# A change to a kernel

A Trainium2 kernel in raw Bass. Each change is traced through the code before it is run; then its result is given, and at the end why.

## The inputs

From the reference program:

~~~python
kernel_name = 'mk_prb_d2_jaxref_r8_78e25d'
~~~

The reference program's inputs, by name, type and shape:

~~~text
L0_attn_x: float32 [8, 256, 256]
L0_attn_Wq: float32 [256, 256]
L0_attn_Wk: float32 [256, 256]
L0_attn_Wv: float32 [256, 256]
L0_attn_Wo: float32 [256, 256]
L0_ffn_gate_w: float32 [8, 256]
L0_ffn_shared_wg: float32 [352, 256]
L0_ffn_shared_wu: float32 [352, 256]
L0_ffn_shared_wd: float32 [256, 352]
L0_ffn_exp_wg: float32 [8, 176, 256]
L0_ffn_exp_wu: float32 [8, 176, 256]
L0_ffn_exp_wd: float32 [8, 256, 176]
L1_attn_W_d_q: float32 [85, 256]
L1_attn_b_d_q: float32 [85]
L1_attn_q_norm_g: float32 [85]
L1_attn_q_norm_b: float32 [85]
L1_attn_W_u_q: float32 [256, 85]
L1_attn_b_u_q: float32 [256]
L1_attn_W_d_kv: float32 [136, 256]
L1_attn_b_d_kv: float32 [136]
L1_attn_kv_norm_g: float32 [128]
L1_attn_kv_norm_b: float32 [128]
L1_attn_W_u_kv: float32 [384, 128]
L1_attn_b_u_kv: float32 [384]
L1_attn_W_o: float32 [256, 256]
L1_attn_b_o: float32 [256]
L1_ffn_gate_W_packed: int32 [2048, 128]
L1_ffn_gate_scales: float32 [2048, 8]
L1_ffn_up_W_packed: int32 [2048, 128]
L1_ffn_up_scales: float32 [2048, 8]
L1_ffn_down_W_packed: int32 [256, 1024]
L1_ffn_down_scales: float32 [256, 64]
~~~

## The kernel

This version passes the check below. Parts that the changes do not touch are left out, as marked.

~~~python
from contextlib import ExitStack
import concourse.bass as bass
from concourse import mybir
F32 = mybir.dt.float32
F32R = mybir.dt.float32r
BF16 = mybir.dt.bfloat16
F16 = mybir.dt.float16
I32 = mybir.dt.int32
U16 = mybir.dt.uint16
U32 = mybir.dt.uint32
ALU = mybir.AluOpType
ACT = mybir.ActivationFunctionType
AX = mybir.AxisListType
P = 128
# ... lines 15 to 18 left out
NT = 512
# ... lines 20 to 37 left out
H, DH, DN, DR = 16, 16, 8, 8
D_Q, D_KV = D // 3, D // 2
C_W = D_Q + D_KV + DR
SCALE = float(DH) ** -0.5
SLOT = 6 * DH
# ... lines 43 to 83 left out
def transformer_blocks(nc, xT, xtok, w0, wa, turn_w, biasc, biasv, cols, spread_c, bo, ones_c, ident_c, identb_c,
                       mask_c, ones_rows, route_c, qs4, x1s, w4s, xs0, xs1, ys0, ys1, out):
    ctx = ExitStack()
    with ctx:
        def sb(name, shape, dt, where=ctx):
            return where.enter_context(nc.sbuf_tensor(name, shape, dt))
        def sem(name):
            return ctx.enter_context(nc.semaphore(name))
# ... lines 92 to 116 left out
        sq = sb("sq", [P, KD, NT], F32)
# ... lines 118 to 132 left out
        c0 = ExitStack()
        cl = ExitStack()
        late = sb("late", [P, 2 * O_QKV], F32, cl)
        cl.close()
        wqh = sb("wqh", [P, O_QKV], F32R, c0)
        wql = sb("wql", [P, O_QKV], F32R, c0)
        unit = sb("unit", [P, 1], F32, c0)
        rc = sb("rc", [P, R_COLS], F32, c0)
        bx = sb("bx", [P, 4, 6], F32, c0)
        mvx = sb("mvx", [P, G, 4, 2], F32, c0)
        sdx = sb("sdx", [P, G + 1, 4], F32, c0)
        rsx = sb("rsx", [P, G, 4], F32, c0)
        pick = sb("pick", [P, 2, N_EXP * TT], F32, c0)
        best = sb("best", [P, 2, TT], F32, c0)
        total = sb("total", [P, 2, TT], F32, c0)
        sizes = sb("sizes", [P, N_EXP], F32, c0)
        place_f = sb("place_f", [P, 2, TT], F32, c0)
        xn = sb("xn", [P, 4, D], F32, c0)
        lgt1 = sb("lgt1", [P, NT], F32, c0)
        cv = ExitStack()
        hth = sb("hth", [P, 2, D], F32R, cv)
        htl = sb("htl", [P, 2, D], F32R, cv)
        cv.close()
        vs = sb("vs", [P, 2, NT], F32, c0)
        cs = ExitStack()
        stage = sb("stage", [P, NS, STAGE], F32, cs)
        cs.close()
        w4hl = sb("w4hl", [P, 2, 2, QW], F32R, c0)
        ws = sb("ws", [P, 2, 2, QW], I32, c0)
        even = sb("even", [P, 2, QW], I32, c0)
        scl_h = sb("scl_h", [P, 2, QW], BF16, c0)
        vhh, vhl = hh, hl
        vfl = hf
        kvt = vs
        c0.close()
        c1 = ctx
        bc = sb("bc", [P, C_W], F32, c1)
        bv = sb("bv", [P, D], F32, c1)
        gb = sb("gb", [P, COLS], F32, c1)
        bqc = sb("bqc", [P, 2, KD], F32, c1)
        bout = sb("bout", [P, KD], F32, c1)
        spreadf = sb("spreadf", [P, P], F32, c1)
# ... lines 175 to 182 stand in the diff
        crs = sb("crs", [P, 4], F32, c1)
        v3 = sb("v3", [P, 2, H, 3, DH + 1], BF16, c1)
        qT = sb("qT", [P, H, SEQ], BF16, c1)
        kT = sb("kT", [P, H, SEQ], BF16, c1)
        mx = sb("mx", [P, 2, H], F32, c1)
        nm = sb("nm", [P, 2, 2, H], BF16, c1)
        mT = sb("mT", [P, SEQ], BF16, c1)
        spread = sb("spread", [P, P], F32R, c1)
        cth = sb("cth", [P, 2, SEQ], F32R, c1)
        ctl = sb("ctl", [P, 2, SEQ], F32R, c1)
        yh = ctl
        qp = sb("qp", [P, 3, KD, SEQ], BF16, c1)
        kp = sb("kp", [P, 3, KD, SEQ], BF16, c1)
        ph = sb("ph", [P, NP, NT], F16)
        pl = sb("pl", [P, NP, NT], F16)
        flat = lambda t: t[:, :, :].rearrange("p a b -> p (a b)")
        kf = xc[:, 0, :].rearrange("p (m t) -> p m t", m=KD)
        vf = xc[:, 1, :].rearrange("p (t h d) -> p t h d", t=2, h=H)
        qf = flat(sq)[:, 0:KD * SEQ].rearrange("p (m t) -> p m t", m=KD)
        c = flat(sq)[:, KD * NT - 2 * C_W:].rearrange("p (t n) -> p t n", t=2)
        cn = c
# ... lines 204 to 209 stand in the diff
        pv = ctx.enter_context(nc.psum_tensor("pv", [P, NT], F32))
        s_x = [sem(f"x_in{i}") for i in range(2)]
        s_tok = [sem(f"tokens_in{i}") for i in range(G)]
        s_ident = sem("identity_in")
        s_const = sem("constants_in")
        s_ones = sem("rows_of_ones")
        s_bc = sem("latent_biases_in")
        s_stage = [sem(f"weights_in{i}") for i in range(NS)]
        s_whi = sem("weights_hi")
        s_wlo = [sem(f"weights_split{i}") for i in range(2)]
        s_prep = sem("small_set_up")
        s_zero, s_fill = sem("zeros"), [sem(f"rows_cleared{i}") for i in range(2)]
        s_bx, s_sdx, s_rsx, s_xnn = map(sem, ("token_stats", "token_deviation", "token_inverse", "token_normed"))
        s_xt, s_xh0, s_xl0 = map(sem, ("tokens_turned", "tokens_hi", "tokens_split"))
# ... lines 224 to 229 stand in the diff
        s_vs, s_kv, s_scan, s_vh, s_vhh, s_vhl = map(
            sem, ("v_scaled", "kv", "kv_summed", "vhat", "vhat_hi", "vhat_split"))
        s_oproj = sem("vhat_used")
        s_up, s_lgt, s_lg, s_sig, s_rt, s_pfx = map(
            sem, ("up_ahead", "logit_rows", "logits", "scores", "route_steps", "counts"))
        s_disp = [sem(f"rows_out{i}") for i in range(2)]
        s_xs = [sem(f"rows_in{i}") for i in range(FLIGHT)]
        s_tx, s_xth, s_xtl = map(sem, ("rows_turned", "rows_hi", "rows_split"))
        s_egu, s_sil, s_eh, s_eth, s_hth, s_htl, s_ey, s_yo = map(
            sem, ("expert_gate_up", "expert_activated", "expert_gated", "expert_turned", "expert_hi", "expert_split",
                  "expert_down", "expert_rows"))
        s_yd = [sem(f"expert_rows_out{i}") for i in range(2)]
        s_gat = [sem(f"rows_back{i}") for i in range(4)]
        s_cw0, s_cw, s_cbt, s_cadd = map(sem, ("first_rows_weighted", "rows_weighted", "rows_back_turned",
                                               "routed_added"))
        s_gu, s_act, s_h, s_hh, s_hl, s_dn = map(
            sem, ("gate_up", "activated", "gated", "h_hi", "h_split", "h_used"))
        s_res = sem("residual")
        s_out = sem("stored")
        s_ws = [sem(f"codes_scales_in{i}") for i in range(2)]
        s_bits, s_sclh, s_scll, s_code, s_w4 = map(
            sem, ("bit_steps", "scales_hi", "scales_split", "codes", "w4_parts"))
        s_w4out, s_w4in = [sem(f"w4_stored{i}") for i in range(2)], [sem(f"w4_in{i}") for i in range(len(W4_LOADS))]
        s_gate = sem("gate_ready")
        s_cps, s_c, s_bn, s_cstd, s_crs, s_cn, s_ctr, s_ct, s_cth, s_ctl = map(
            sem, ("latents", "latents_biased", "latent_stats", "latent_deviation", "latent_inverse",
                  "latents_normed", "latents_turned", "latents_affine", "latents_hi", "latents_split"))
        s_qkv, s_vb, s_turnw, s_spread = map(sem, ("qkv", "v_biased", "rotary_in_weights", "spread_ready"))
        s_q0, s_qr, s_q1, s_q2 = map(sem, ("q_first", "q_rest", "q_second", "q_third"))
        s_k0, s_kr, s_k1, s_k2 = map(sem, ("k_first", "k_rest", "k_second", "k_third"))
        s_slot = [sem(f"slots_in{i}") for i in range(2)]
        s_s, s_mx, s_nm, s_mtr, s_mT = map(sem, ("score_bank", "score_max", "max_split", "max_turned", "max_in"))
        s_pha, s_phd = sem("probs_hi_by_act"), sem("probs_hi_by_dve")
        s_plp, s_pld = sem("probs_lo_by_pool"), sem("probs_lo_by_dve")
        s_md, s_vsp = sem("max_placed"), sem("values_split")
        s_sT, s_e, s_y, s_yst, s_yn = map(
            sem, ("score_bank_turned", "exponentials", "y_bank", "y_steps", "y_normed"))
        s_ytr, s_yh, s_yl, s_ao = map(sem, ("y_turned", "y_hi", "y_split", "y_used"))
        SETUP0, SETUP1 = 2, 2
        SLOTS = 16 * 12
        def xg(n):
            return x[:, n % 2, :, :]
        def exps(n):
            return act[:, n % NE, :] if n % NE < 2 else ex[:, n % NE - 2, :]
        def h_parts(n):
            i = (n % T0 - 1) % 3 if n < T0 * G else n % 2
# ... lines 276 to 281 stand in the diff
            return tok[:, g, :, :] if g < 3 else xn[:, :, :]
        def tokens(g, i):
            return token_rows(g)[:, i, :]
        def logit_part(u):
            rows = slice(ST_M[2], ST_M[2] + N_EXP)
            return (lgt0, lgt1)[u][rows, :]
        def logit_bank(h):
            return rt[:, 0, :]
        def count_bank(h):
            return pv[:, 2 * P:3 * P]
        def up_bank(g, t):
            return pm if t == T0 - 1 and g % HG == 1 else ring[gate_bank(t) + 1]
        tables = pv[:, :].rearrange("p (a n) -> p a n", n=N_EXP * TT)
        rt = tables[:, 0:4, :]
        filled = pv[:, 3 * P:3 * P + 3 * N_EXP].rearrange("p (a e) -> p a e", e=N_EXP)
        def x_parts(g):
            return (xh, xl) if g % 2 == 0 else (xh1, xl1)
        def gate_bank(t):
            return 2 * ((t + 1) % 2)
        def back_rows(c):
            apart = lambda t: t[:, c % 2, :].rearrange("p (b d) -> p b d", d=D)
            if c < 7:
                return (yg[:, :, :], ex[:, 0, :].rearrange("p (b d) -> p b d", d=D),
                        ex[:, 1, :].rearrange("p (b d) -> p b d", d=D), xn[:, 0:2, :])[c % 4]
            if c == 7:
                return apart(act)
            return apart(act if c % 4 < 2 else ex)
        def turned_in(q):
            i = q % TILES
            if i % 2 == 0 and i // 2 + 1 < PAIRS:
                return pair_of(q) + 1
            if q == TILES - 2:
                return PAIRS
            return None
        def pair_done(q):
            return pair_of(q) if q % TILES % 2 or q % TILES == TILES - 1 else None
        def pair_of(q):
            return PAIRS * (q // TILES) + q % TILES // 2
        def pair_tiles(pp):
            first = 2 * (pp % PAIRS)
            return min(2, TILES - first)
        xs_d, ys_d = (xs0, xs1), (ys0, ys1)
        rows_late = late[:, 4 * D:8 * D].rearrange("p (b d) -> p b d", d=D)
# ... lines 325 to 350 left out
        def staged(n):
# ... lines 352 to 354 left out
            return (late[:, 8 * D:8 * D + half], xc[:, :, :].rearrange("p k t -> p (k t)")[:, 0:half],
                    sq[:, :, :].rearrange("p k t -> p (k t)")[:, 0:3 * D])[n - EARLY]
        lo_of = {0: [0, 2, 4, 6, 8, 10, 11, 12, 14], 1: [1, 3, 5, 7, 9, 13]}
        def w0k(off, width, k, a, b):
            return slice(off + k * width + a, off + k * width + b)
# ... lines 360 to 382 left out
        def _(sp):
# ... lines 384 to 431 left out
            def clear(h):
                rows = xs_d[h].rearrange("(t p) d -> p t d", p=P)
                sp.dma_start(rows, yg[:, 0, :].unsqueeze(1).to_broadcast([P, TILES, D])).then_inc(s_fill[h], 16)
# ... lines 435 to 512 left out
            def place(nb):
                for m in range(KD):
                    rows = slice(8 * m, 8 * m + 8)
                    def q_slots(part):
                        for i in Q_SLOTS[part]:
                            sp.dma_start(qT[i * DH:(i + 1) * DH, rows, :], qp[:, part, m, :]).then_inc(s_slot[m], 16)
                    def k_slots(part):
                        for i in K_SLOTS[part]:
                            sp.dma_start(kT[i * DH:(i + 1) * DH, rows, :], kp[:, part, m, :]).then_inc(s_slot[m], 16)
# ... lines 522 to 531 left out
                    sp.wait_ge(s_q2, nb + 1)
# ... lines 533 to 555 left out
        def _(pe):
# ... lines 557 to 572 left out
            def ln_var(n):
# ... lines 574 to 578 left out
                for i in range(4):
                    for k in range(halves):
                        mm = pe.matmul(ln_bank(n)[:, i:i + 1], sq[:, k, i * P:(i + 1) * P], ones[:, 0:1],
                                       start=i == 0 and k == 0, stop=k == halves - 1, skip_group_check=True)
                mm.then_inc(s_var, 1)
            def ln_wide(n):
                pe.wait_ge(s_rstd, n - G + 1)
                for i in range(4):
                    mm = pe.matmul(ln_bank(n)[:, i * P:(i + 1) * P], lnc[:, 1, i:i + 1].to_broadcast([P, P]), identf[:, :],
# ... lines 588 to 603 left out
            def down(tile_no, col, rows, last, first=False):
                pe.wait_ge(s_hl, tile_no + 1)
                th, tl = h_parts(tile_no)
                for m in range(KD):
                    s = slice(col + m * P, col + (m + 1) * P)
# ... lines 609 to 638 left out
            def qkv(g, m, j):
                which, bank, done = ((2, (0, 3), s_v), (1, (1, 0), s_k), (0, (2, 1), s_q))[j]
# ... lines 641 to 647 left out
                for k in range(KD):
# ... lines 649 to 651 left out
                    mm = prod(ring[bank[m]][:, :], (wqh[:, s], wql[:, s]), xi[:, k, :], xo[:, k, :], k == 0, k == KD - 1)
# ... lines 653 to 707 left out
            def expert_in(q, at):
# ... lines 709 to 713 left out
                for k in range(KD):
                    tok = slice(t * D + k * P, t * D + (k + 1) * P)
# ... lines 716 to 731 left out
            def expert_out(q, at):
# ... lines 733 to 739 left out
                for c in range(2):
                    tok = slice(c * P, (c + 1) * P)
# ... lines 742 to 747 left out
            def latents(nb):
# ... lines 749 to 751 left out
                for t in range(2):
                    tok = slice(hb * SEQ + t * P, hb * SEQ + (t + 1) * P)
# ... lines 754 to 844 left out
            def up_q(nb):
                pe.wait_ge(s_ctl, 2 * nb + 2)
                for m in range(KD):
                    s = slice(A_UQ + m * P, A_UQ + (m + 1) * P)
# ... lines 849 to 851 left out
            def up_k(nb):
# ... lines 853 to 856 left out
                for m in range(KD):
                    s = slice(A_UKV + m * P, A_UKV + (m + 1) * P)
# ... lines 859 to 874 left out
            def scores(nb, *fills):
                for j in fills:
# ... lines 877 to 889 left out
                    heads = range(4 * f, 4 * f + 4) if i == 0 else range(2 * (f - 4), 2 * (f - 4) + 2)
                    for n, h in enumerate(heads):
                        o = ring[j % 2][:, n * width:(n + 1) * width]
                        pe.matmul(o, qT[0:SLOT, h, i * P:(i + 1) * P], kT[0:SLOT, h, 0:width], start=n == 0, stop=False,
                                  skip_group_check=True)
                    on_diagonal(ring[j % 2], len(heads), i * P, maskq).then_inc(s_s, 1)
            def on_diagonal(bank, heads, at, mask):
                blocks = bank[:, :].rearrange("p (n w) -> p n w", n=heads)[:, :, at:at + P]
                return pe.matmul(blocks, ident[:, :], mask[:, :].unsqueeze(1).to_broadcast([P, heads, P]), start=False,
                                 stop=True, skip_group_check=True)
            def turn_max(nb):
                pe.wait_ge(s_nm, 2 * nb + 2)
                if nb % 2 == 0:
                    pe.wait_ge(s_kr, 2 * nb + 2)
                mbank = ring[3][:, :].bitcast(BF16)
                for i in range(2):
                    mm = pe.transpose(mbank[0:2 * H, i * P:(i + 1) * P],
                                      nm[:, i, :, :].rearrange("p a h -> p (a h)"), ident[:, :])
                mm.then_inc(s_mtr, 1)
            def probs(nb, *fills):
                for f in fills:
                    if f == 0:
                        pe.wait_ge(s_ones, 16)
                        pe.wait_ge(s_md, 32 * (nb + 1))
                        pe.wait_ge(s_mx, 12 * nb + 12)
                    if f >= 2:
                        pe.wait_ge(s_e, 12 * nb + f - 1)
                    hg, part = f // 3, f % 3
                    kt = 0 if part < 2 else 1
                    heads = range(4 * hg + 2 * part, 4 * hg + 2 * part + 2) if kt == 0 else \
                        range(4 * hg, 4 * hg + 4)
                    width = SEQ - kt * P
                    for n, h in enumerate(heads):
                        o = ring[f % 2][:, n * width:(n + 1) * width]
                        pe.matmul(o, kT[0:SLOT + 2, h, kt * P:(kt + 1) * P], qT[0:SLOT + 2, h, kt * P:SEQ], start=n == 0,
                                  stop=False, skip_group_check=True)
                    on_diagonal(ring[f % 2], len(heads), 0, maskk).then_inc(s_sT, 1)
            def values(nb, hg):
                n = 4 * nb + hg
                pe.wait_ge(s_pha, 2 * n + 2)
                pe.wait_ge(s_phd, n + 1)
                pe.wait_ge(s_plp, 2 * n + 2)
                pe.wait_ge(s_pld, n + 1)
                if hg == 0:
                    pe.wait_ge(s_mT, nb + 1)
# ... lines 935 to 941 stand in the diff
                        o = bank[:, (4 * i + hn) * 51:(4 * i + hn + 1) * 51]
                        for kt in range(i + 1):
                            if kt == 0:
                                slot, col = (3 * n + hn // 2) % NP, (hn % 2) * SEQ + i * P
                            else:
                                slot, col = (3 * n + 2) % NP, hn * P
                            vv = v3[:, kt, 4 * hg + hn, :, :].rearrange("p s d -> p (s d)")
                            pe.matmul(o, ph[:, slot, col:col + P], vv, start=kt == 0, stop=False,
                                      skip_group_check=True)
                            mm = pe.matmul(o, pl[:, slot, col:col + P], vv, start=False, stop=kt == i,
# ... lines 952 to 958 stand in the diff
                                          y[:, i, 8 * m:8 * m + 8, :].rearrange("p h d -> p (h d)"), identf[:, :])
                mm.then_inc(s_ytr, 1)
            def project(nb):
                g, hb = nb // 2, nb % 2
                pe.wait_ge(s_yl, nb + 1)
                for m in range(KD):
                    for k in range(KD):
                        s = w0k(A_O, D, k, m * P, (m + 1) * P)
                        mm = prod(acc[:, m, hb * SEQ:(hb + 1) * SEQ], (ah[:, s], al[:, s]), yh[:, k, :],
                                  yl[:, k, :], False, False)
                    if nb == BATCHES - 1 and m == 0:
                        mm.then_inc(s_ao0, 1)
                mm.then_inc(s_ao, 1)
            def half1(g, t, half):
                bank = pv if half else ring[2] if second_gate(t) else pm
                for k in range(KD):
                    c = gate_up_at(t, half, k)
                    mm = prod(bank[:, :], (wh[:, c:c + P], wl[:, c:c + P]), xh[:, k, :], xl[:, k, :], k == 0,
                              k == KD - 1)
                return mm
            for g in range(G):
                b0, b1 = 2 * g, 2 * g + 1
                def gate1(t):
                    n = T0 * G + g * T1 + t
                    if g == 0 and t == 0:
                        pe.wait_ge(s_w4, 2 * (step_of(5) + 1))
                    elif g == 0 and t % 4 == 0:
                        pe.wait_ge(s_w4in[t // 4 - 1], 32)
                    if g == 0 and t == 4:
                        pe.wait_ge(s_w4, 4 * NQ)
                    if g == 0 and t == 0:
                        pe.wait_ge(s_yo, HALVES * PAIRS - 1)
                    if t == 9:
                        pe.wait_ge(s_vb, b1 + 1)
                    elif t == 15 and g < G - 1:
                        pe.wait_ge(s_xn, g + 2)
                    elif not second_gate(t):
                        pe.wait_ge(s_act, n - second_gate(t - 1))
                    half1(g, t, 0).then_inc(s_gate, 1)
                def up1(t):
                    n = T0 * G + g * T1 + t
                    pe.wait_ge(s_h, n)
# ... lines 1001 to 1121 left out
        def _(a):
            def ln_square(n):
                a.wait_ge(s_xc, n - G + 1)
                a.activation(sq[:, :, :], xc[:, :, :], ACT.Square).then_inc(s_sq, 1)
# ... lines 1126 to 1145 left out
            def activate(n, bank, rows, func):
# ... lines 1147 to 1149 left out
                a.activation(act[0:rows, n % 2, :], bank[0:rows, :], func).then_inc(s_act, 1)
# ... lines 1151 to 1166 left out
            def logit_rows(g):
                rows = slice(ST_M[2], ST_M[2] + N_EXP)
# ... lines 1169 to 1212 left out
            def expert_rows(pp):
# ... lines 1214 to 1217 left out
                bank = (pm, pv)[pp % 2][:, 0:n * D].rearrange("p (t d) -> p t d", t=n)
                a.activation(rows_from(pp), bank, ACT.Copy).then_inc(s_yo, 1)
# ... lines 1220 to 1324 left out
            def activate1(n):
                a.wait_ge(s_gate, n - T0 * G + 1)
                a.wait_ge(s_hl, n - 1)
                bank = ring[2] if second_gate((n - T0 * G) % T1) else pm
                a.activation(hf[:, n % 2, :], bank[:, :], ACT.Gelu_apprx_tanh).then_inc(s_act, 1)
            def place_max(nb):
                a.wait_ge(s_mtr, nb + 1)
                a.activation(mT[0:2 * H, :], ring[3][:, :].bitcast(BF16)[0:2 * H, 0:SEQ], ACT.Copy).then_inc(s_mT, 1)
                a.wait_ge(s_mT, nb + 1)
                for part in range(2):
                    a.dma_start(qT[SLOT + part:SLOT + part + 1, :, :], mT[part * H:(part + 1) * H, :]).then_inc(s_md, 16)
# ... lines 1336 to 1351 left out
            def y_hi(nb):
                a.wait_ge(s_ytr, nb + 1)
# ... lines 1354 to 1458 left out
        def _(pool):
# ... lines 1460 to 1469 left out
            def w4_parts(k):
# ... lines 1471 to 1486 left out
                pool.tensor_tensor(hi, w, scl_h[:, n % 2, :], ALU.mult).then_inc(s_w4, 1)
                pool.tensor_tensor(lo, w, scl(n), ALU.mult).then_inc(s_w4, 1)
# ... lines 1489 to 1564 left out
            pool.memset(v3[:, :, :, :, DH:], 0.0).then_inc(s_prep, 1)
            pool.wait_ge(s_prep, SETUP0 + 1)
            pool.memset(v3[:, :, :, 0, DH:], 1.0).then_inc(s_prep, 1)
            pool.wait_ge(s_prep, SETUP0 + SETUP1)
            def split_values(nb):
# ... lines 1570 to 1573 left out
                part = lambda i: v3[:, :, :, i, 0:DH]
# ... lines 1575 to 1581 left out
            def add_halves(n):
# ... lines 1583 to 1585 left out
                pool.tensor_tensor(xsum, xg(n)[:, 0, :], xg(n)[:, 1, :], ALU.add).then_inc(s_xsum, 1)
            def add_squares(n):
                pool.wait_ge(s_sq, n - G + 1)
                pool.tensor_tensor(sq[:, 0, :], sq[:, 0, :], sq[:, 1, :], ALU.add).then_inc(s_sqsum, 1)
# ... lines 1590 to 1635 left out
        def _(v):
            def sub(dst, src, hi):
                return v.tensor_tensor(dst, src, hi.bitcast(F32), ALU.subtract)
            def ln_centre(n):
# ... lines 1640 to 1643 left out
                mean = ln_bank(n).unsqueeze(1).to_broadcast([P, KD, NT])
                v.tensor_tensor(xc[:, :, :], xg(n), mean, ALU.subtract).then_inc(s_xc, 1)
            def ln_inverse(n):
# ... lines 1647 to 1649 left out
                v.reciprocal(lnc[:, 1, :], lnc[:, 0, :]).then_inc(s_rstd, 1)
            def ln_scale(n):
                v.wait_ge(s_wide, n - G + 1)
                v.tensor_tensor(xc[:, :, :], xc[:, :, :], ln_bank(n).unsqueeze(1).to_broadcast([P, KD, NT]),
                                ALU.mult).then_inc(s_xn, 1)
# ... lines 1655 to 1670 left out
            def token_norm(g):
                v.wait_ge(s_sdx, g + 1)
                v.reciprocal(rsx[:, g, :], sdx[:, g, :]).then_inc(s_rsx, 1)
                v.wait_ge(s_rsx, g + 1)
                for i in range(4):
                    v.tensor_scalar(tokens(g, i), tokens(g, i), mvx[:, g, i, 0:1], rsx[:, g, i:i + 1],
                                    ALU.subtract, ALU.mult).then_inc(s_xnn, 1)
# ... lines 1678 to 1684 left out
            over_e = lambda ap: ap.unsqueeze(2).to_broadcast([P, TT, N_EXP])
            over_i = lambda ap: ap.unsqueeze(2).to_broadcast([P, N_EXP, TT])
            def choose(h, a):
                n = ROUTE_STEPS * h + 6 * a
                desc = rc[:, R_DESC:R_DESC + N_EXP].unsqueeze(1).to_broadcast([P, TT, N_EXP])
# ... lines 1690 to 1694 left out
                else:
                    v.wait_ge(s_rt, n - 1)
                    v.scalar_tensor_tensor(out=ie(score), in0=first, scalar=-2.0, in1=ie(rt[:, 0, :]), op0=ALU.mult,
                                           op1=ALU.add).then_inc(s_rt, 1)
                    v.wait_ge(s_rt, n)
                v.tensor_reduce(best[:, a, :], ie(score), AX.X, ALU.max).then_inc(s_rt, 1)
# ... lines 1701 to 1703 left out
                v.tensor_tensor(ie(rt[:, 2, :]), ie(rt[:, 1, :]), desc, ALU.mult).then_inc(s_rt, 1)
                v.wait_ge(s_rt, n + 3)
                v.tensor_reduce(total[:, a, :], ie(rt[:, 2, :]), AX.X, ALU.max).then_inc(s_rt, 1)
# ... lines 1707 to 1709 left out
            def shares(h):
                r = ROUTE_STEPS * h
                v.wait_ge(s_rt, r + 11)
                v.tensor_tensor(rs[:, 0, :], pick[:, 0, :], pick[:, 1, :], ALU.add).then_inc(s_rt, 1)
                v.scalar_tensor_tensor(out=total[:, 0, :], in0=best[:, 1, :], scalar=1e-20, in1=best[:, 0, :],
                                       op0=ALU.add, op1=ALU.add).then_inc(s_rt, 1)
                v.wait_ge(s_rt, r + 13)
                v.reciprocal(total[:, 1, :], total[:, 0, :]).then_inc(s_rt, 1)
                v.wait_ge(s_rt, r + 14)
                v.scalar_tensor_tensor(out=share[:, h, :, :], in0=best[:, :, :], scalar=ROUTE_SCALE,
                                       in1=total[:, 1:2, :].to_broadcast([P, 2, TT]), op0=ALU.mult,
                                       op1=ALU.mult).then_inc(s_rt, 1)
            def offsets(h):
# ... lines 1723 to 1726 left out
                v.tensor_scalar(tot, count_bank(h)[:, n:2 * n], float(D), None, ALU.mult).then_inc(s_rt, 1)
                v.wait_ge(s_rt, r + 16)
                v.tensor_tensor_scan(incl, rc[:, R_MASK:R_MASK + n], tot, 0.0, ALU.mult, ALU.add).then_inc(s_rt, 1)
                v.wait_ge(s_rt, r + 17)
                v.tensor_scalar(size, ei(incl)[:, :, TT - 1], ROUND, None, ALU.add).then_inc(s_rt, 1)
# ... lines 1732 to 1737 left out
                v.tensor_tensor_scan(end, unit[:, :].to_broadcast([P, N_EXP]), sizes[:, :], 0.0, ALU.mult,
                                     ALU.add).then_inc(s_rt, 1)
                v.wait_ge(s_rt, r + 21)
                v.tensor_tensor(base, end, sizes[:, :], ALU.subtract).then_inc(s_rt, 1)
            def positions(h):
# ... lines 1743 to 1746 left out
                v.tensor_tensor(dest, dest, count_bank(h)[:, 0:n], ALU.add).then_inc(s_rt, 1)
                v.wait_ge(s_rt, r + 24)
                v.tensor_tensor(ei(rt[:, 3, :]), ei(dest), over_i(base), ALU.add).then_inc(s_rt, 1)
                v.wait_ge(s_rt, r + 25)
                v.tensor_tensor(rt[:, 1:3, :], pick[:, :, :], rt[:, 3:4, :].to_broadcast([P, 2, n]),
                                ALU.mult).then_inc(s_rt, 1)
                v.wait_ge(s_rt, r + 26)
                v.tensor_reduce(place_f[:, :, :], rt[:, 1:3, :].rearrange("p a (e i) -> p a i e", i=TT), AX.X,
                                ALU.add).then_inc(s_rt, 1)
                v.wait_ge(s_rt, r + 27)
                v.tensor_copy(slot[:, h, :, :], place_f[:, :, :]).then_inc(s_rt, 1)
            def owners(h):
                r = ROUTE_STEPS * h
                past = rs[0:1, 0:3, :].rearrange("p a b -> p (a b)").rearrange("p (j e) -> p j e", e=N_EXP)
                v.tensor_tensor(past, rc[0:1, R_START:R_START + 24].unsqueeze(2).to_broadcast([1, 24, N_EXP]),
                                filled[0:1, 2:3, :].to_broadcast([1, 24, N_EXP]), ALU.is_ge).then_inc(s_rt, 1)
                v.wait_ge(s_rt, r + 29)
                v.tensor_reduce(rt[0:1, 3, 0:24], past, AX.X, ALU.add).then_inc(s_rt, 1)
                v.wait_ge(s_rt, r + 30)
                v.tensor_scalar(w_at[0:1, h, :], rt[0:1, 3, 0:24], float(N_EXP - 1), float(E_COLS), ALU.min,
                                ALU.mult).then_inc(s_rt, 1)
            def attention(g, m):
# ... lines 1769 to 1773 left out
                v.tensor_tensor(vfl[:, m, :], ring[(1, 0)[m]][:, :], vs[:, m, :], ALU.mult).then_inc(s_kv, 1)
                v.wait_ge(s_kv, n + 1)
                for b in range(NT // SEQ):
                    cols = slice(b * SEQ, (b + 1) * SEQ)
                    v.tensor_tensor_scan(kvt[:, m, cols], unit[:, :].to_broadcast([P, SEQ]), vfl[:, m, cols], 0.0,
                                         ALU.mult, ALU.add).then_inc(s_scan, 1)
                v.wait_ge(s_scan, 2 * n + 2)
                v.wait_ge(s_q, n + 1)
                v.tensor_tensor(vfl[:, m, :], ring[(2, 1)[m]][:, :], kvt[:, m, :], ALU.mult).then_inc(s_vh, 1)
# ... lines 1783 to 1786 left out
            def residual(g):
                v.wait_ge(s_dn, T0 * (g + 1))
                v.wait_ge(s_x[g % 2], 16 * (g // 2 + 1))
                v.tensor_tensor(xg(g), xg(g), acc[:, :, :], ALU.add).then_inc(s_res, 1)
# ... lines 1791 to 1794 left out
            def expert_gated(q):
# ... lines 1796 to 1798 left out
                v.tensor_tensor(gates[:, 2 + q % 2, 0:E_FF], gates[:, q % 2, 0:E_FF], ring[q % 2][:, E_FF:2 * E_FF],
                                ALU.mult).then_inc(s_eh, 1)
# ... lines 1801 to 1804 left out
            def weigh_rows(c):
# ... lines 1806 to 1808 left out
                v.scalar_tensor_tensor(out=rows[:, 1, :], in0=rows[:, 1, :], scalar=share[:, h, 1, i:i + 1],
                                       in1=rows[:, 0, :], op0=ALU.mult, op1=ALU.add).then_inc(s_cw, 1)
            def add_rows(c):
# ... lines 1812 to 1815 left out
                v.tensor_tensor(to, to, back_bank(c).rearrange("p (k t) -> p k t", k=KD),
                                ALU.add).then_inc(s_cadd, 1)
            def turn_weights():
# ... lines 1819 to 1822 left out
                v.tensor_tensor(own, own, part(1), ALU.mult).then_inc(s_turnw, 1)
                v.tensor_tensor(part(0), part(0), part(2), ALU.mult).then_inc(s_turnw, 1)
                v.wait_ge(s_turnw, 2)
                v.tensor_tensor(own, own, part(0), ALU.add).then_inc(s_turnw, 1)
# ... lines 1827 to 1834 left out
            def code_join(k):
                j, n = k % 2, k // 2
                if j == 0:
                    v.wait_ge(s_sclh, n + 1)
                    v.scalar_tensor_tensor(out=scl(n), in0=scl(n), scalar=F4_UNIT,
                                           in1=scl_h[:, n % 2, :], op0=ALU.mult, op1=ALU.subtract).then_inc(s_scll, 1)
# ... lines 1841 to 1843 left out
            def gated(n, bank, rows):
# ... lines 1845 to 1849 left out
                v.tensor_tensor(hf[0:rows, n % 2, :], act[0:rows, n % 2, :], bank[0:rows, :],
                                ALU.mult).then_inc(s_h, 1)
# ... lines 1852 to 1912 left out
            seg = (slice(0, D_Q), slice(D_QR, D_QR + D_KV))
            def bias_latents(nb):
# ... lines 1915 to 1917 left out
                both = lambda ap: ap.unsqueeze(1).to_broadcast([P, 2, ap.shape[1]])
                v.tensor_tensor(c[:, :, :], ring[2][:, :].rearrange("p (t n) -> p t n", t=2)[:, :, 0:C_W], both(bc[:, :]),
                                ALU.add).then_inc(s_c, 1)
# ... lines 1921 to 1969 left out
            def gated1(n):
                v.wait_ge(s_act, n + 1)
                v.wait_ge(s_gu, n + 1)
                v.tensor_tensor(hf[:, n % 2, :], hf[:, n % 2, :], pv[:, :], ALU.mult).then_inc(s_h, 1)
            def norm_latents(nb):
                v.wait_ge(s_cstd, nb + 1)
                v.wait_ge(s_bn, 8 * nb + 8)
                v.reciprocal(crs[:, :], cstd[:, :]).then_inc(s_crs, 1)
                v.wait_ge(s_crs, nb + 1)
                for t in range(2):
                    for w in range(2):
                        i = 2 * t + w
                        v.tensor_scalar(cn[:, t, seg[w]], c[:, t, seg[w]], mv[:, i, 0:1], crs[:, i:i + 1],
                                        ALU.subtract, ALU.mult).then_inc(s_cn, 1)
# ... lines 1984 to 1987 left out
            tiles = lambda bank: bank[:, :].rearrange("p (t n) -> p t n", t=2)
            both = lambda ap: ap.unsqueeze(1).to_broadcast([P, 2, ap.shape[1]])
            def turn_bias():
                v.wait_ge(s_const, 16 * 9)
                v.tensor_tensor(bqc[:, :, :], gb[:, C_BQ:C_BQ + 4].rearrange("p (i m) -> p i m", i=2),
                                gb[:, C_COS:C_COS + 4].rearrange("p (i m) -> p i m", i=2), ALU.mult).then_inc(s_turnw, 1)
                v.wait_ge(s_turnw, 4)
                v.tensor_tensor(bqc[:, 0, :], bqc[:, 0, :], bqc[:, 1, :], ALU.add).then_inc(s_turnw, 1)
            def q_rest(nb):
                v.wait_ge(s_q0, 2 * nb + 2)
                for m in range(KD):
                    v.scalar_tensor_tensor(out=qf[:, m, :], in0=ring[2][:, m * SEQ:(m + 1) * SEQ],
                                           scalar=bqc[:, 0, m:m + 1], in1=qp[:, 0, m, :], op0=ALU.add,
                                           op1=ALU.subtract).then_inc(s_qr, 1)
            def q_third(nb):
                v.wait_ge(s_q1, nb + 1)
                v.tensor_tensor(qp[:, 2, :, :], qf, qp[:, 1, :, :], ALU.subtract).then_inc(s_q2, 1)
            def k_rest(nb):
                v.wait_ge(s_k0, 2 * nb + 2)
                for m in range(KD):
                    v.scalar_tensor_tensor(out=kf[:, m, :], in0=ring[3][:, m * SEQ:(m + 1) * SEQ],
                                           scalar=gb[:, C_BK + m:C_BK + m + 1], in1=kp[:, 0, m, :], op0=ALU.add,
                                           op1=ALU.subtract).then_inc(s_kr, 1)
            def k_third(nb):
                v.wait_ge(s_k1, nb + 1)
                v.tensor_tensor(kp[:, 2, :, :], kf, kp[:, 1, :, :], ALU.subtract).then_inc(s_k2, 1)
            def bias_v(nb):
                v.wait_ge(s_qkv, 3 * nb + 3)
                if nb:
                    v.wait_ge(s_vsp, 4 * nb)
                v.tensor_tensor(vf.rearrange("p t h d -> p t (h d)"), tiles(ring[2]), both(bv[:, :]),
                                ALU.add).then_inc(s_vb, 1)
            def maxima(nb, *fills):
                for j in fills:
                    v.wait_ge(s_s, 12 * nb + j + 1)
                    f = FILLS[j]
                    i = 0 if f < 4 else 1
                    nh = 4 if i == 0 else 2
                    h0 = 4 * f if i == 0 else 2 * (f - 4)
                    v.tensor_reduce(mx[:, i, h0:h0 + nh], ring[j % 2][:, :].rearrange("p (n k) -> p n k", n=nh),
                                    AX.X, ALU.max).then_inc(s_mx, 1)
            def split_max(nb):
                v.wait_ge(s_mx, 12 * (nb + 1))
                v.tensor_scalar(nm[:, :, 0, :], mx[:, :, :], -1.0, None, ALU.mult).then_inc(s_nm, 1)
# ... lines 2032 to 2051 stand in the diff
                if n >= NP:
                    v.wait_ge(s_y, (n - NP) // 3 + 1)
                v.tensor_reduce(ph[:, n % NP, :], exps(n).unsqueeze(2), AX.X, ALU.max).then_inc(s_phd, 1)
            def probs_lo(nb, hg):
                n = 12 * nb + 3 * hg + 2
                v.wait_ge(s_pha, 2 * (n // 3) + 2)
                v.tensor_tensor(pl[:, n % NP, :], exps(n), ph[:, n % NP, :], ALU.subtract).then_inc(s_pld, 1)
            def y_lo(nb):
                v.wait_ge(s_yh, nb + 1)
                if nb >= 1:
                    v.wait_ge(s_ao, nb)
                sub(yl[:, :, :], ring[3][:, :].rearrange("p (k t) -> p k t", k=KD), yh[:, :, :]).then_inc(s_yl, 1)
            for g in range(G):
                b0, b1 = 2 * g, 2 * g + 1
                tile1 = lambda t: gated1(T0 * G + g * T1 + t)
                if g == 0:
                    turn_bias()
                    norm_latents(b0)
                tile1(0)
                if g == 0:
                    v.wait_ge(s_w4, 4 * NQ)
                latents_lo(b0)
                q_rest(b0)
                q_third(b0)
                tile1(1)
                k_rest(b0)
                k_third(b0)
                tile1(2)
                bias_v(b0)
                back0 = 4 * g + 4
                if g < G - 1:
                    weigh_rows(back0)
                tile1(3)
                if g < G - 1:
                    weigh_rows(back0 + 1)
                bias_latents(b1)
                latent_stats(b1)
                maxima(b0, 0, 1)
                latent_spread(b1)
                if g < G - 1:
                    add_rows(back0)
                    add_rows(back0 + 1)
                maxima(b0, 2, 3)
                norm_latents(b1)
                tile1(4)
                if g < G - 1:
                    weigh_rows(back0 + 2)
                maxima(b0, 4, 5)
                if g < G - 1:
                    weigh_rows(back0 + 3)
                maxima(b0, 6, 7)
                latents_lo(b1)
                maxima(b0, 8, 9)
                if g < G - 1:
                    add_rows(back0 + 2)
                    add_rows(back0 + 3)
                tile1(5)
                maxima(b0, 10, 11)
                split_max(b0)
                q_rest(b1)
                tile1(6)
                q_third(b1)
                k_rest(b1)
                bias_v(b1)
                if g == 0:
                    for done in s_w4out:
                        v.wait_ge(done, 16 * STORES)
                probs_hi(b0, 0)
                tile1(7)
                probs_lo(b0, 0)
# ... lines 2122 to 2136 stand in the diff
                maxima(b1, 4, 5)
                tile1(10)
                maxima(b1, 6, 7)
                if g < G - 1:
                    v.wait_ge(s_vsp, 8 * (g + 1))
                    v.wait_ge(s_ao, 2 * g + 1)
                    ln_centre(G + g + 1)
                maxima(b1, 8, 9, 10, 11)
                split_max(b1)
                tile1(11)
                tile1(12)
                if g < G - 1:
                    ln_inverse(G + g + 1)
                    ln_scale(G + g + 1)
                probs_hi(b1, 0)
                tile1(13)
# ... lines 2153 to 2167 stand in the diff
                else:
                    n = T0 * G + MLP // P * G - 1
                    v.wait_ge(s_hh, n + 1)
                    v.wait_ge(s_hl, n)
                    th, tl = h_parts(n)
                    sub(tl[:, :], hf[:, n % 2, :], th[:, :]).then_inc(s_hl, 1)
                y_lo(b1)
                if g < G - 1:
                    bias_latents(b1 + 1)
                    latent_stats(b1 + 1)
                    latent_spread(b1 + 1)
                    norm_latents(b1 + 1)
                v.wait_ge(s_dn, T0 * G + T1 * (g + 1))
                def add_out(j):
                    return v.scalar_tensor_tensor(out=xg(g)[:, j, :], in0=acc[:, j, :], scalar=bout[:, j:j + 1],
                                                  in1=xg(g)[:, j, :], op0=ALU.add, op1=ALU.add)
                if g < G - 1:
                    v.wait_ge(s_ao, b1 + 1)
                    add_out(0)
                    add_out(1).then_inc(s_res, 1)
                else:
                    v.wait_ge(s_ao0, 1)
                    add_out(0).then_inc(s_half, 1)
                    v.wait_ge(s_ao, b1 + 1)
                    add_out(1).then_inc(s_res, 1)
def _layouts(i):
    import numpy as np
    a = {k: np.asarray(v) for k, v in i.items()}
    f = np.float32
    perm = np.concatenate([np.arange(0, D, 2), np.arange(1, D, 2)])
    def rows2(w):
        return w.reshape(P, KD, -1)
    def tiles(w, n):
        full = np.zeros((n * P, w.shape[1]), f)
        full[:w.shape[0]] = w
        return full.reshape(n, P, -1).transpose(1, 0, 2)
    flat = lambda parts: np.ascontiguousarray(np.concatenate([p.reshape(P, -1) for p in parts], 1))
    def expert(e):
        gate_up = rows2(np.concatenate([a["L0_ffn_exp_wg"][e].T, a["L0_ffn_exp_wu"][e].T], 1))
        down = np.zeros((P, 2, D), f)
        down[:E_CH] = a["L0_ffn_exp_wd"][e].T[:, perm].reshape(2, E_CH, D).transpose(1, 0, 2)
        return [gate_up, down]
    w0 = flat([rows2(a["L0_attn_Wq"].T), rows2(a["L0_attn_Wk"].T), rows2(a["L0_attn_Wv"].T),
# ... lines 2211 to 2218 left out
    kv = np.arange(D + H * DN).reshape(H, DN + DH)
    up_kv = a["L1_attn_W_u_kv"].T
    keys, keys_b = np.zeros((P, D), f), np.zeros(D, f)
    for m in range(KD):
        to, rows = slice(m * P, m * P + H // KD * DN), kv[8 * m:8 * m + 8, :DN].T.ravel()
        keys[:, to], keys_b[to] = up_kv[:, rows], a["L1_attn_b_u_kv"][rows]
    spread = np.zeros((P, DH, H // KD), f)
# ... lines 2226 to 2228 left out
    order_q = np.arange(D).reshape(KD, H // KD, DH).transpose(0, 2, 1).ravel()
    wa = flat([rows2(dn), tiles(a["L1_attn_W_u_q"].T[:, order_q], 1), tiles(keys, 1), tiles(up_kv[:, values], 1),
               tiles(a["L1_attn_W_o"].T[:, perm], KD)])
    inv = ((1.0 / 10000.0) ** (np.arange(0, DR, 2, dtype=f) / DR)).astype(f)
    angle = (np.arange(H, dtype=f)[:, None] * inv[None, :])[:, None, :]
    one, zero = np.ones((H, 1, DN), f), np.zeros((H, 1, DN), f)
    cos = np.concatenate([one, np.cos(angle), np.cos(angle)], 2).astype(f).reshape(D)
    sin = np.concatenate([zero, np.sin(angle), -np.sin(angle)], 2).astype(f).reshape(D)
    other = np.arange(D).reshape(H, DH)
# ... lines 2238 to 2265 left out
    return {
# ... lines 2267 to 2271 left out
        "ones_rows": bf16(np.ones((2, H * SEQ), f)).reshape(2, H, SEQ),
# ... lines 2273 to 2293 left out
~~~

## The check

Each version is built for the chip and then run in the instruction-level simulator with its race detector on. The run must end, and the outputs must be finite and agree with the reference within bounds. A version can fail by a data race, a semaphore race, a deadlock, NaN or inf, wrong values, a read of memory that it has not written, or a refusal by the build. The simulator fills memory that was never written with NaN and refuses most reads of bytes that still belong to an earlier tile. The race detector takes semaphore waits and drains, with what follows from them, as order. Queue order serves between TensorE's matmuls and transposes, except in the row-tile case below; on another engine it does not order a compute instruction's write after an earlier compute instruction's read, whatever the distance. It also counts as data races, when nothing orders them, two engines on one PSUM bank and 32-partition quadrant, reads included; two matmuls from different row tiles of one tiling mode into one bank and quadrant; and two Pool instructions in which different Q7 cores both read or both write the same 16 partitions, the cores being counted from each operand's start partition. A wait on an engine's compute instruction covers its earlier compute instructions. Most reads of SBUF or PSUM bytes last written under another tensor's name are refused, padding included.

## Change 1, to the kernel above

~~~diff
--- before.py
+++ after.py
@@ -175,8 +175,7 @@
         ident = sb("ident", [P, P], BF16, c1)
         maskq = sb("maskq", [P, P], BF16, c1)
         maskk = sb("maskk", [P, P], BF16, c1)
-        ys = sb("ys", [P, 8, DH + 1], F32, c1)
-        yr = sb("yr", [P, 8], F32, c1)
+        yr = sb("yr", [P, 2, H], F32, c1)
         bst = sb("bst", [P, 4, 6], F32, c1)
         mv = sb("mv", [P, 4, 2], F32, c1)
         cstd = sb("cstd", [P, 4], F32, c1)
@@ -204,6 +203,7 @@
         xsum = yg[:, :, :].rearrange("p a d -> p (a d)")
         ctf = std[:, :].rearrange("p (w t) -> p w t", w=2)
         y = std[:, :].rearrange("p (i h d) -> p i h d", i=2, h=H)
+        ys = flat(sq)[:, 0:2 * H * (DH + 1)].rearrange("p (i h d) -> p i h d", i=2, h=H)
         acc = ctx.enter_context(nc.psum_tensor("acc", [P, KD, NT], F32))
         ring = [ctx.enter_context(nc.psum_tensor(f"ring{i}", [P, NT], F32)) for i in range(4)]
         pm = ctx.enter_context(nc.psum_tensor("pm", [P, NT], F32))
@@ -224,6 +224,7 @@
         s_mean, s_xc, s_sq, s_var, s_std = map(sem, ("mean", "centred", "squares", "variance", "deviation"))
         s_rstd, s_xn, s_xh, s_xl = map(sem, ("inverse_deviation", "normed", "normed_hi", "normed_split"))
         s_wide = sem("inverse_on_all_partitions")
+        s_yr = sem("sums_inverted")
         s_half, s_ao0 = map(sem, ("last_group_first_half_added", "last_projection_first_half"))
         s_xsum, s_sqsum = map(sem, ("feature_halves_added", "square_halves_added"))
         s_v, s_k, s_q = map(sem, ("v_product", "k_product", "q_product"))
@@ -276,6 +277,8 @@
             return (hh[:, i, :], hl[:, i, :]) if i < 2 else (hh2[:, :], hl2[:, :])
         def h_before(n):
             return n - 3 if n < T0 * G else n - 2
+        def norms_until(nb, heads):
+            return 3 * (nb // 2) + (nb % 2 + (heads > 3) if nb % 2 else 1)
         def ln_bank(n):
             return acc[:, 0, :] if n <= G else ring[2][:, :]
         def token_rows(g):
@@ -935,7 +938,7 @@
                     pe.wait_ge(s_kr, 2 * (nb + 2 - nb % 2))
                     pe.wait_ge(s_vsp, 4 * (nb + 1))
                 else:
-                    pe.wait_ge(s_yst, 2 * n - 1)
+                    pe.wait_ge(s_yst, n)
                 bank = ring[3]
                 for i in range(2):
                     for hn in range(4):
@@ -952,7 +955,7 @@
                                            skip_group_check=True)
                 mm.then_inc(s_y, 1)
             def turn_y(nb):
-                pe.wait_ge(s_yn, 4 * nb + 4)
+                pe.wait_ge(s_yn, norms_until(nb, 4))
                 for m in range(KD):
                     for i in range(2):
                         mm = pe.transpose(ring[3][:, m * SEQ + i * P:m * SEQ + (i + 1) * P],
@@ -2032,20 +2035,24 @@
                 v.wait_ge(s_nm, 2 * nb + 1)
                 v.scalar_tensor_tensor(out=nm[:, :, 1, :], in0=mx[:, :, :], scalar=-1.0, in1=nm[:, :, 0, :],
                                        op0=ALU.mult, op1=ALU.subtract).then_inc(s_nm, 1)
-            def normalize(nb, hg):
+            def sum_parts(nb, hg):
                 n = 4 * nb + hg
                 v.wait_ge(s_y, n + 1)
-                if n >= 1:
-                    v.wait_ge(s_yn, n)
-                bank = ring[3][:, 0:8 * 51].rearrange("p (x s d) -> p x d s", x=8, s=3)
-                v.tensor_reduce(ys[:, :, :], bank, AX.X, ALU.add).then_inc(s_yst, 1)
-                v.wait_ge(s_yst, 2 * n + 1)
-                v.reciprocal(yr[:, :], ys[:, :, DH]).then_inc(s_yst, 1)
-                v.wait_ge(s_yst, 2 * n + 2)
-                v.tensor_tensor(y[:, :, 4 * hg:4 * hg + 4, :],
-                                ys[:, :, 0:DH].rearrange("p (i h) d -> p i h d", i=2),
-                                yr[:, :].rearrange("p (i h) -> p i h", i=2).unsqueeze(3).to_broadcast([P, 2, 4, DH]),
-                                ALU.mult).then_inc(s_yn, 1)
+                if hg == 0:
+                    v.wait_ge(s_q2, nb + 2 - nb % 2)
+                    if nb:
+                        v.wait_ge(s_yn, norms_until(nb - 1, 4))
+                bank = ring[3][:, 0:8 * 51].rearrange("p (i h s d) -> p i h d s", i=2, h=4, s=3)
+                v.tensor_reduce(ys[:, :, 4 * hg:4 * hg + 4, :], bank, AX.X, ALU.add).then_inc(s_yst, 1)
+            def normalize(nb, a, b):
+                v.wait_ge(s_yst, 4 * nb + b)
+                h = slice(4 * a, 4 * b)
+                if nb and a == 0:
+                    v.wait_ge(s_ytr, nb)
+                v.reciprocal(yr[:, :, h], ys[:, :, h, DH]).then_inc(s_yr, 1)
+                v.wait_ge(s_yr, norms_until(nb, b))
+                v.tensor_tensor(y[:, :, h, :], ys[:, :, h, 0:DH],
+                                yr[:, :, h].unsqueeze(3).to_broadcast([P, 2, 4 * (b - a), DH]), ALU.mult).then_inc(s_yn, 1)
             def probs_hi(nb, hg):
                 n = 12 * nb + 3 * hg + 1
                 v.wait_ge(s_e, n + 1)
@@ -2122,15 +2129,16 @@
                 k_third(b1)
                 probs_hi(b0, 1)
                 probs_lo(b0, 1)
-                normalize(b0, 0)
+                sum_parts(b0, 0)
                 probs_hi(b0, 2)
                 probs_lo(b0, 2)
-                normalize(b0, 1)
+                sum_parts(b0, 1)
                 probs_hi(b0, 3)
                 probs_lo(b0, 3)
-                normalize(b0, 2)
+                sum_parts(b0, 2)
                 tile1(8)
-                normalize(b0, 3)
+                sum_parts(b0, 3)
+                normalize(b0, 0, 4)
                 tile1(9)
                 maxima(b1, 0, 1, 2, 3)
                 y_lo(b0)
@@ -2153,15 +2161,17 @@
                 probs_lo(b1, 0)
                 probs_hi(b1, 1)
                 probs_lo(b1, 1)
-                normalize(b1, 0)
+                sum_parts(b1, 0)
                 probs_hi(b1, 2)
                 probs_lo(b1, 2)
-                normalize(b1, 1)
+                sum_parts(b1, 1)
                 probs_hi(b1, 3)
                 probs_lo(b1, 3)
-                normalize(b1, 2)
+                sum_parts(b1, 2)
                 tile1(14)
-                normalize(b1, 3)
+                normalize(b1, 0, 3)
+                sum_parts(b1, 3)
+                normalize(b1, 3, 4)
                 tile1(15)
                 if g < G - 1:
                     ln_lo(G + g + 1)
~~~

### Trace

1. The diff, hunk by hunk.
- Buffers: `ys` [P,8,17] is dropped, and `yr` grows from [P,8] to [P,2,H].
- `ys` becomes a view of `sq`, flat elements 0:544, shaped (i 2, h 16, d 17).
- New semaphore `s_yr`.
- New helper `norms_until(nb, heads)`.
- `values`: the wait on `s_yst` goes from `2*n - 1` to `n`.
- `turn_y`: the wait on `s_yn` goes from `4*nb + 4` to `norms_until(nb, 4)`.
- `normalize(nb, hg)` is split into `sum_parts(nb, hg)` (ring[3] into `ys`, `s_yst`) and `normalize(nb, a, b)` (`ys` into `yr` into `y`, `s_yr`, `s_yn`).
- Call sites: b0 gets four sums and one `normalize(b0, 0, 4)`. b1 gets sums 0 to 2, `normalize(b1, 0, 3)`, sum 3, `normalize(b1, 3, 4)`.

2. Space and overlap inside `sq`. SBUF shrinks: 544 bytes per partition leave with `ys`, and `yr` grows from 32 to 128 bytes. `sq` holds 2*512 = 1024 floats. KD is 2 (two entries index every m pair), so D = 256, D_Q = 85, D_KV = 128, and C_W = 221. `c` starts at 1024 - 442 = 582. `ys` ends at 544, so it misses `c`. It does cover `qf` (0:512) and the squares of `ln_square`.

3. Does `sum_parts(b0, 0)` overwrite `qf` too early? For nb = 0 it waits `s_q2 >= 0 + 2 - 0 = 2`. `q_third(b1)` makes the second increment, and it sits earlier on the same engine, so there is no hang. `q_third` itself waits on `s_q1`, so the reader that makes the second part has finished as well. For nb = 1 the wait is 1 + 2 - 1 = 2, the same value. This overlap is ordered.

4. The layer-norm squares. `ln_square` writes all of `sq` after `s_xc`, and `ln_centre` runs between b0's normalisation and b1's sums. `y_lo(b0)` stands earlier on DVE. It waits `s_yh`, which follows `s_ytr`, which follows `s_yn >= norms_until(0, 4)` = 1, the single increment of b0. So b0's reads of `ys` precede the squares. Before b1's sums, `ln_scale` waits `s_wide`, which comes after `ln_inverse` and the variance products. The printed chain covers it.

5. Operand legality. The new reduce reads ring[3] as i 2, h 4, d 17, s 3, four free dimensions on one PSUM input. The access pattern is a start plus a 4-D step/count list, with partitions taken separately. It writes fp32 into SBUF, and the reduced axis is innermost. The product has three free dimensions. Nothing printed forbids either.

6. `values` and `s_yst`. There is now one increment per (nb, hg), so after sum n the count is n + 1. `values` for hg >= 1 waits for n, meaning sums 0 to n-1 are done and the bank may be refilled. For n = 1 it waits 1; for n = 7 it waits 7. `normalize(1, 0, 3)` waits 4 + 3 = 7, after sums 4, 5, 6; `normalize(1, 3, 4)` waits 8. All correct. `values` for n = 7 needs sum 6, which precedes `normalize(b1, 0, 3)`, so no cycle arises there.

7. What does `norms_until` return? The line is `return 3 * (nb // 2) + (nb % 2 + (heads > 3) if nb % 2 else 1)`. The conditional binds loosest, so an odd nb gives `nb % 2 + (heads > 3)` and an even nb gives 1.
- nb 0, heads 4: 0 + 1 = 1.
- nb 1, heads 3: 0 + 1 + 0 = 1.
- nb 1, heads 4: 0 + 1 + 1 = 2.
- nb 2, heads 4: 3 + 1 = 4.
- nb 3, heads 3: 3 + 1 = 4; heads 4: 5.

8. The true counts. Each `normalize` call adds one to `s_yr` and one to `s_yn`: b0's call gives 1, `normalize(b1, 0, 3)` gives 2, `normalize(b1, 3, 4)` gives 3. The next group gives 4, 5, 6. Even batches match the helper (1, 4). Odd batches do not: the helper says 1 and 2 where the counts are 2 and 3.

9. Consequence within DVE, g = 0, `normalize(1, 0, 3)`. `v.reciprocal(yr[:, :, h], ys[:, :, h, DH]).then_inc(s_yr, 1)` takes `s_yr` from 1 to 2. The following `v.wait_ge(s_yr, norms_until(nb, b))` waits for 1, which `normalize(0, 0, 4)` already supplied. The `tensor_tensor` then reads `yr` heads 0:12 with nothing ordering it after the reciprocal's write. The Trainium skill's VectorE page says the drain between Vector instructions does not make a same-engine read-after-write safe, and that a semaphore between them removes the stale read. `normalize(1, 3, 4)` repeats it: the wait for 2 is met by the (0, 3) reciprocal while its own makes 3. Could an intervening wait close the gap? Reciprocal, wait and product are adjacent in the function, so no.

10. Consequence across engines. `turn_y(1)` waits `s_yn >= 2`. The product of heads 0:12 reaches 2; the product of heads 12:16 makes 3. PE may transpose `y` (all 16 heads) while DVE has still to write heads 12 to 15. `values` for hg 3 precedes this and depends only on sum 6, so nothing printed forces the last product first. The ring[3] read by `sum_parts(1, 3)` could also meet the transposes into ring[3], since its completion, `s_yst` = 8, is not in `turn_y`'s wait. That is a second unordered pair, on a PSUM bank.

11. The remaining users. `sum_parts(2, 0)` waits `s_yn >= norms_until(1, 4)` = 2 rather than 3, weak against the last read of `ys`. `normalize(2, 0, 4)` waits `s_ytr >= 2`, the right number, though a transpose may have run early. The low thresholds lie below reachable counts, so none can hang. All increments of `s_yr` and `s_yn` come from DVE in order, which is not a case of two different increments racing for one wait.

12. Weighing. The move into `sq`, the `s_yst` renumbering and the shapes hold. The helper is one short for every odd batch. The first meeting is at g = 0, b1, in `normalize(b1, 0, 3)`, where the product reads `yr` unordered with the reciprocal just before it, on every schedule because the wait is already satisfied. The transpose of `y` ahead of heads 12 to 15 comes later. Wrong values could follow, but with the race detector on, the forecast is a data race report first.

Verdict before the run: it fails with a data race (chance of passing: 3 in 100).

### Result

The version failed with a data race.

~~~text
RaceCondition: Single-core race (core 0)
READ(yr) without proper synchronization with prior op WRITE(yr) which is DVE instruction #509, but this READ is only synchronized with DVE instructions through #507.
Prior Instruction I-11563 : DVE Reciprocal wait:S[y_turned]>=1 out=[dt.float32@yr_set:[[32, 128], [16, 2], [1, 12]]] in=[dt.float32@sq_set+16:[[1024, 128], [272, 2], [17, 12]]]  update:S[sums_inverted]++1
Current Instruction I-11565 : DVE TensorTensor wait:S[sums_inverted]>=1 out=[dt.float32@std_set:[[512, 128], [256, 2], [1, 192]]] in=[dt.float32@sq_set:[[1024, 128], [272, 2], [17, 12], [1, 16]], dt.float32@yr_set:[[32, 128], [16, 2], [1, 12], [0, 16]]] op=AluOpType.mult  update:S[y_normed]++1
~~~

## Trying a fix

Steps 8 and 9 found this fault: the TensorTensor I-11565 waits `sums_inverted` >= 1, already met, so Reciprocal #509's write of `yr` is unordered; it is synchronized only through #507. The odd branch of `norms_until` needs one more, which also mends `turn_y` and `sum_parts`.

~~~diff
--- before.py
+++ after.py
@@ -279,5 +279,5 @@
             return n - 3 if n < T0 * G else n - 2
         def norms_until(nb, heads):
-            return 3 * (nb // 2) + (nb % 2 + (heads > 3) if nb % 2 else 1)
+            return 3 * (nb // 2) + (2 + (heads > 3) if nb % 2 else 1)
         def ln_bank(n):
             return acc[:, 0, :] if n <= G else ring[2][:, :]
~~~

The helper now gives 1, 2, 3, then 4, 5, 6, the true counts after each call, so each product waits for its own reciprocal and `turn_y` for heads 12 to 15. Every threshold is reached by earlier DVE work, so no new cycle appears. The remaining risk is a hidden overlap of `ys` with another user of `sq`; the printed waits on `s_q2`, `s_yh` and `s_wide` appear to order those. A pass is likely. Chance of passing: 91 in 100.

The patched version passed the check.

The run confirms that the build, the order and the values hold with thresholds 1, 2, 3 and then 4, 5, 6; the patched version was not run on a chip. The patch cures the fault at its source and keeps the whole change. It gives up only the early starts that the short counts allowed. The other callers, `turn_y` and `sum_parts`, use the same line, so no further place needs mending, though no run tested them alone.

## Why change 1 failed

The deciding rule comes from the message and from the Trainium skill's VectorE page: order on that engine does not by itself make a read after a write safe, and the check wants a wait that covers the write or an explicit drain between the two.

Before the change, `v.wait_ge(s_yst, 2 * n + 2)` counted each reciprocal itself, and `4 * nb + 4` in `turn_y` counted all the products of the batch.

A chip would be harmed, likely: the page measured stale same-engine reads, including the tail of a tile just written. This kernel was not run on one.

The trace in hindsight. The forecast was right. Steps 7 to 9 decided it. One wording in step 10 is false: it says `values` for hg 3 "depends only on sum 6", but it also waits on `s_pha`, `s_phd`, `s_plp` and `s_pld`. The transposes it describes are a likely second fault, which the failing run stopped too early to show; the patched version lacks it, as `turn_y` there waits for 3.

Step 4 rests partly on left-out lines of `ln_var` and `ln_inverse`, so its "The printed chain covers it" claims too much, and step 5 rests on "Nothing printed forbids". The patched version's pass, with all else unchanged, settles these for the check: the build and the simulator.

To carry over. When one wait per instruction is replaced by a counting helper over uneven calls, tabulate its value for each call beside the running increments; a threshold one too low is met by an earlier call and does not order the call that it was meant to cover.
